# A change to a kernel

A Trainium2 kernel in raw Bass. Each change is traced through the code before it is run; then its result is given, and at the end why.

## The inputs

The reference program's inputs, by name, type and shape:

~~~text
L0_attn_x: float32 [2, 2048, 256]
L0_attn_Wqkv_w: float32 [768, 256]
L0_attn_Wqkv_b: float32 [768]
L0_attn_proj: float32 [24, 16]
L0_attn_out_w: float32 [256, 256]
L0_attn_out_b: float32 [256]
L0_ffn_cn_w1: float32 [256, 256]
L0_ffn_cn_b1: float32 [256]
L0_ffn_cn_w2: float32 [256, 128]
L0_ffn_cn_b2: float32 [128]
L0_ffn_cn_w3: float32 [128, 64]
L0_ffn_cn_b3: float32 [64]
L0_ffn_cn_w4: float32 [64, 1]
L0_ffn_cn_b4: float32 [1]
L0_ffn_gc_w1: float32 [256, 128]
L0_ffn_gc_b1: float32 [128]
L0_ffn_gc_w2: float32 [128, 64]
L0_ffn_gc_b2: float32 [64]
L0_ffn_gc_w3: float32 [64, 1]
L0_ffn_gc_b3: float32 [1]
L0_ffn_adaptive_range: float32 [1]
~~~

## The kernel

This version passes the check below. Parts that the changes do not touch are left out, as marked.

~~~python
from contextlib import ExitStack
from math import sqrt
import concourse.bass as bass
from concourse import mybir
ds = bass.ds
ALU = mybir.AluOpType
ACT = mybir.ActivationFunctionType
F32 = mybir.dt.float32
F16 = mybir.dt.float16
BF16 = mybir.dt.bfloat16
AX_X = mybir.AxisListType.X
P = 128
LN_EPS = 1e-5
FEATURE_EPS = 1e-4
MASKED = -30000.0
D1, D2, D3 = 256, 128, 64
PACKED = {}
for _name, _width in (("w1", 2 * D1), ("w2", 2 * D2), ("w3", D3), ("w4", 1), ("b1", 2), ("b2", 1), ("b3", 1), ("b4", 1),
                      ("g1", 2 * P), ("g2", D3), ("g3", 1), ("gb1", 1), ("gb2", 1), ("gb3", 1), ("rng", 1)):
# ... lines 20 to 26 stand in the diff
    NBLK = BATCH * SEQ // P
    BLK_B = SEQ // P
    HALVES = DM // P
    TILE = 512
    TILES_B = SEQ // TILE
    BLK_T = TILE // P
# ... lines 33 to 37 left out
    with ExitStack() as keep:
        def sb(name, shape, dt, scope=keep):
            return scope.enter_context(nc.sbuf_tensor(name, shape, dt))
        def psum(name, shape, scope, dt=F32):
# ... lines 42 to 46 left out
        ident = sb("ident", [P, P], F32)
# ... lines 48 to 94 left out
        def ffn(name, first, last, stage=None):
            TILES = BATCH * TILES_B
            assert CYCLES == 3 and TILES_B == 4 and BATCH == 2 and MCH == HALVES == 2
            HALF = TILE // 2
# ... lines 99 to 643 left out
        STRIP = 32
        PER_G = P // STRIP
        GROUPS = HEADS // PER_G
        HALF_HEADS = HEADS // 2
        SCALE = DH ** -0.5
        X_SCALE = sqrt(SCALE)
        FSCALE = 4096.0
        UNSCALE = 1.0 / (FSCALE * FSCALE)
        WSCALE = 64.0
        LOCAL_SHARE = 1.0 - SCALE
        assert DH == 16 and FEAT == 24 and GROUPS == 4 and PER_G == 4
        def first_ffn_and_attention():
            with ExitStack() as scope:
                w_v = [sb(f"w_v_{part}", [P, HALVES, DM], F16, scope) for part in ("high", "low")]
                w_qf = [sb(f"w_qf_{part}", [P, HALVES, HEADS * FEAT], F16, scope) for part in ("high", "low")]
                attn_kept = sb("attn_kept", [P, KEPT_COLS], F32, scope)
                w_o = attn_kept[:, 0:HALVES * DM].rearrange("p (k n) -> p k n", k=HALVES)
                b_v, b_o = attn_kept[:, 2 * DM:3 * DM], attn_kept[:, 3 * DM:4 * DM]
# ... lines 662 to 671 stand in the diff
                mask_q = sb("mask_q", [P, P], BF16, scope)
                triangles = sb("triangles", [P, 2, STRIP], BF16, scope)
# ... lines 674 to 681 stand in the diff
                    PARTS_TOKENS = NBLK * P
                    early_blocks = 5 * BLK_T
                    rows = sb("stage_rows", [P, STAGE_COLS], F32, outer)
                    wq_rows = rows[:, 0:HALVES * DM].rearrange("p (i c) -> p i c", i=HALVES)
                    wT = [rows[:, (1 + i) * HALVES * DM:(2 + i) * HALVES * DM].rearrange("p (k n) -> p k n", k=HALVES)
                          for i in range(3)]
# ... lines 688 to 700 stand in the diff
                    ones_sq = sb("ones_sq", [P, P], F32, outer)
                    strip_head = sb("strip_head", [P, PER_G], F32, outer)
                    split = sb("qk_split", [P, 2, 4, HALVES, TILE], F16, outer)
# ... lines 704 to 728 left out
                    def k32(n):
                        return stage["yz"][:, 0, n % 2, :, :]
                    def k_sq(n):
                        return stage["yz"][:, 1, n % 2, :, :]
                    def q32():
                        return stage["yz"][:, 2, 0, :, :]
                    def q_sq():
                        return stage["yz"][:, 2, 1, :, :]
                    def logs_of(n):
                        return (stage["yz"][:, 3, :, :, :] if n % 2 == 0 else stage["y_next"][:, 0:2, :, :])\
                            .rearrange("p a b q -> p (a b) q")
# ... lines 740 to 743 left out
                    def norm_bank():
                        return stage["ps4"][:, 1, :]
                    def log_bank(s):
                        return stage["ps2" if s % 2 == 0 else "ps3"][:, :]
# ... lines 748 to 752 left out
                    def on_sync(sp):
                        sp.dma_start(rows[:, :], attn_rows).then_inc(loaded, 16)
# ... lines 755 to 780 stand in the diff
                        nc.gpsimd.memset(ones_sq[:, :], 1.0).then_inc(blank, 1)
                        pool.wait_ge(blank, 1)
                        selected = [0]
                        def select(view, op, fill, base, pattern, mult):
                            selected[0] += 1
                            nc.gpsimd.affine_select(out=view, in_=view, compare_op=op, fill=fill, base=base,
# ... lines 787 to 794 stand in the diff
                        for r in range(PER_G):
                            strip_rows = slice(r * STRIP, (r + 1) * STRIP)
                            select(ident_strips[strip_rows, :, :], ALU.not_equal, 1.0, 0, [[0, PER_G], [-1, STRIP]], 1)
# ... lines 798 to 806 stand in the diff
                    def low_parts(pool):
                        for n in range(STAGES):
                            for ready, high, source, part in ((k_low_ready, k_high_ready, k32(n), 1), (q_low_ready, q_high_ready, q32(), 3)):
                                pool.wait_ge(high, n + 1)
# ... lines 811 to 831 left out
                    def weights_high(act):
# ... lines 833 to 835 left out
                        for k in range(HALVES):
                            act.wait_ge(feat_product, k + 1)
                            nc.scalar.activation(w_qf[0][:, k, :], stage["ps1"][:, k, 0:HEADS * FEAT], ACT.Copy,
                                                 scale=X_SCALE * WSCALE).then_inc(high_kept, 1)
                    def prepare(dve):
                        dve.wait_ge(loaded, 32)
# ... lines 842 to 857 stand in the diff
                            nc.vector.scalar_tensor_tensor(pair[1][:, :, :], src, scale, pair[0][:, :, :], ALU.mult, ALU.subtract)
                        for k in range(HALVES):
                            dve.wait_ge(high_kept, 3 + k + 1)
                            low = nc.vector.scalar_tensor_tensor(w_qf[1][:, k, :], stage["ps1"][:, k, 0:HEADS * FEAT],
# ... lines 862 to 867 left out
                    def on_tensor(pe):
# ... lines 869 to 890 left out
                        def logs(n):
                            pe.wait_ge(k_sq_ready, n + 1)
                            for i in range(HALVES):
                                for j, (left, right) in enumerate(((lift_k, k32(n)), (lift_sq, k_sq(n)))):
                                    for q in range(2):
# ... lines 896 to 901 left out
                                        if j == 1:
                                            m.then_inc(log_product, 1)
                        def norms(n):
# ... lines 905 to 912 stand in the diff
# ... lines 913 to 946 left out
                    def on_scalar(act):
                        def splits(n, which):
# ... lines 949 to 957 left out
                            if n >= 2:
                                act.wait_ge(split_stored[n % 2], 16 * 12 * (n // 2))
                            nc.scalar.activation(split[:, n % 2, part, :, :], source, ACT.Copy).then_inc(ready, 1)
                        def keep_logs(n):
# ... lines 962 to 971 stand in the diff
# ... lines 972 to 1000 left out
                    def x_lows(dve, n):
                        for pair in range(2):
                            dve.wait_ge(x_high_ready, 2 * n + pair + 1)
                            at = (n * BLK_T + 2 * pair) * P
                            nc.vector.tensor_tensor(x_low[:, :, at:at + 2 * P].rearrange("p h (j c) -> p h j c", j=2),
                                                    stage["ps_turn"][:, pair, :, :].rearrange("p j (h c) -> p h j c", h=HALVES),
                                                    x_high[:, :, at:at + 2 * P].rearrange("p h (j c) -> p h j c", j=2),
# ... lines 1008 to 1014 stand in the diff
# ... lines 1015 to 1076 left out
                def attention_blocks(outer):
                    RING = 4
                    LAST = NBLK - 1
                    ITEMS, ROWS, GS = 4, 2, 2
# ... lines 1081 to 1091 left out
                    def added_until(n):
                        return sum(adds_state(i) for i in range(n + 1))
# ... lines 1094 to 1101 left out
                    with ExitStack() as scope:
                        q_parts = [sb(f"q_{part}", [P, 3, GROUPS, P], F16, scope) for part in ("high", "low")]
# ... lines 1104 to 1106 left out
                        qf_tok = sb("qf_tok", [P, HEADS, FEAT], F32, scope)
                        qf_pad = sb("qf_pad", [P, HEADS, STRIP], F32, scope)
                        qf_max = sb("qf_max", [P, HEADS], F32, scope)
                        g_scale = sb("g_scale", [P, HEADS], F32, scope)
                        log_blk = sb("log_blk", [P, GROUPS, P], F32, scope)
# ... lines 1112 to 1117 left out
                        qf_parts = [sb(f"qf_{part}", [P, 2, GROUPS, P], F16, scope) for part in ("high", "low")]
                        qf_high, qf_low = qf_parts
                        neg_max = sb("neg_max", [P, GROUPS, PER_G], BF16, scope)
                        max_rows = sb("max_rows", [HEADS, P], BF16, scope)
# ... lines 1122 to 1136 left out
                        pairs = [psum(f"pair{i}", [P, 2, 512], scope) for i in range(3)]
# ... lines 1138 to 1144 stand in the diff
                        cleared = S("cleared")
                        qk_loaded = [S(f"qk_loaded{i}") for i in range(3)]
                        vq_product, v_ready, qf_ready = S("vq_product"), S("v_ready"), S("qf_ready")
                        qf_max_ready, qf_shifted, g_scale_ready = S("qf_max_ready"), S("qf_shifted"), S("g_scale_ready")
# ... lines 1149 to 1165 left out
                        def wait(eng, signal, count):
                            if count > 0:
                                eng.wait_ge(signal, count)
# ... lines 1169 to 1172 left out
                        with nc.Block() as block:
# ... lines 1174 to 1206 left out
                            def _(sp):
                                def load_queries_keys(n):
# ... lines 1209 to 1230 stand in the diff
                                            ends = dict(start=(k == 0 and i == 0), stop=(k == HALVES - 1 and i == 2))
                                            nc.tensor.matmul(dst[:, 0, 0:DM], x_part[:, k, n * P:(n + 1) * P], w_v[part][:, k, :],
                                                             **ends)
                                            m = nc.tensor.matmul(dst[:, 1, 0:HEADS * FEAT], x_part[:, k, n * P:(n + 1) * P],
                                                                 w_qf[part][:, k, :], **ends)
                                    m.then_inc(vq_product, 1)
# ... lines 1237 to 1247 left out
                                def query_scores(n, g):
                                    if g == 0:
                                        pe.wait_ge(qk_loaded[n % 3], 48 * (n // 3 + 1))
                                        wait(pe, p_ready, GROUPS * (n - 1))
                                    if g == 1:
                                        pe.wait_ge(qs_max, GROUPS * n + 1)
                                    if g == 2:
                                        wait(pe, f_ready, GROUPS * (n - 1) + 2)
                                    if g == 3:
                                        pe.wait_ge(qs_max, GROUPS * n + 3)
                                    dst = pairs[Q_PAIR[g]]
# ... lines 1259 to 1308 left out
                                def feature_scores(n, g):
                                    if g == 0:
                                        pe.wait_ge(qf_low_ready, n + 1)
# ... lines 1312 to 1321 stand in the diff
                                        pe.wait_ge(f_ready, GROUPS * n + 3)
                                    dst = pairs[F_PAIR[g]]
# ... lines 1324 to 1366 left out
                                def weighted_probs(n, half):
                                    pe.wait_ge(p_ready, GROUPS * n + 2 * half + 2)
                                    if half == 0:
                                        pe.wait_ge(v_ready, n + 1)
                                        wait(pe, local_kept, n)
# ... lines 1372 to 1378 stand in the diff
                                        pe.wait_ge(p_ready, GROUPS * n + 1)
                                    if g == 2:
                                        wait(pe, ctx_parts, 2 * n)
                                        pe.wait_ge(qs_max, GROUPS * min(n + 1, LAST) + 2)
                                    if g == 3:
                                        wait(pe, y_ready, n)
# ... lines 1385 to 1399 stand in the diff
                                        for gi in range(GS):
# ... lines 1401 to 1432 left out
                                for s in range(NBLK + 1):
# ... lines 1434 to 1439 stand in the diff
                                        feature_scores(before, 0)
# ... lines 1441 to 1445 left out
                                    if older >= 0:
# ... lines 1447 to 1454 stand in the diff
                                    if now:
                                        query_scores(s, 2)
# ... lines 1457 to 1476 stand in the diff
                                turn_sums(LAST, SUM_PAIR)
                                pe.wait_ge(f_ready, GROUPS * NBLK)
                                turn_context(LAST, TURN_PAIR)
# ... lines 1480 to 1492 stand in the diff
                                    act.wait_ge(log_loaded, 16 * (n + 1))
                                    for g in range(GROUPS):
                                        a = nc.scalar.activation(log_blk[:, g, :], log_blk[:, g, :], ACT.Exp,
                                                                 bias=neg_kmax[:, n:n + 1, g:g + 1].rearrange("p a b -> p (a b)"))
# ... lines 1497 to 1514 left out
                                def turned_features(n):
                                    act.wait_ge(turned, n + 1)
                                    dst = pairs[TURN_PAIR]
                                    wait(act, state_read, read_until(n - 2))
                                    wait(act, qf_low_ready, n - 1)
                                    nc.scalar.activation(flat(qf32[:, n % 2, :, :]), dst[:, 0, :], ACT.Copy)\
# ... lines 1521 to 1526 stand in the diff
                                        .then_inc(qf_high_ready, 1)
# ... lines 1528 to 1532 left out
                                def probabilities(n, g):
                                    act.wait_ge(ks_product, GROUPS * n + g + 1)
                                    wait(act, local_done, 2 * n - 1 + g // 2)
                                    src = pairs[K_PAIR[g]][:, :, :].rearrange("p b (g s q) -> p (b g) s q", s=2, q=P)
                                    if len(sides(n)) == 2:
                                        nc.scalar.activation(probs[:, g, :, :, :].rearrange("p h s q -> p (h s q)"),
                                                             src.rearrange("p h s q -> p (h s q)"), ACT.Exp)\
                                            .then_inc(p_ready, 1)
                                    else:
                                        nc.scalar.activation(probs[:, g, :, 0, :], src[:, :, 0, :], ACT.Exp)\
# ... lines 1543 to 1549 stand in the diff
                                    act.wait_ge(lift_arg_ready, n + 1)
                                    wait(act, norm_parts, 2 * (n - 2))
                                    nc.scalar.activation(lift_exp[:, n % 3, :], lift_arg[:, :], ACT.Exp)\
                                        .then_inc(lift_exp_ready, 1)
                                def keep_sums(n):
                                    act.wait_ge(local_done, 2 * (n + 1))
                                    wait(act, sums_turned, n)
# ... lines 1557 to 1592 stand in the diff
                                    src = pairs[VALUE_PAIR]
                                    dve.wait_ge(vq_product, n + 1)
                                    wait(dve, qf_pad_ready, n)
                                    nc.vector.scalar_tensor_tensor(
# ... lines 1597 to 1605 stand in the diff
                                                                   src[:, 0, 0:DM].rearrange("p (h d) -> p h d", d=DH), 1.0 / WSCALE,
# ... lines 1607 to 1612 stand in the diff
                                    nc.vector.tensor_tensor(g_scale[:, :], qf_max[:, :],
                                                            g_base[:, n:n + 1, :].rearrange("p a h -> p (a h)"), ALU.add)\
                                        .then_inc(g_scale_ready, 1)
                                def pad_features(n):
                                    dve.wait_ge(qf_exp_ready, n + 1)
                                    wait(dve, turned, n)
                                    nc.vector.tensor_scalar(qf_pad[:, :, 0:FEAT], qf_tok[:, :, :], FEATURE_EPS, FSCALE,
                                                            ALU.add, ALU.mult).then_inc(qf_pad_ready, 1)
                                def maximum(n, g):
                                    half, rows = divmod(g, 2)
                                    dve.wait_ge(qs_product, GROUPS * n + g + 1)
                                    if g == 0:
                                        wait(dve, max_turned, n)
                                        wait(dve, lift_arg_ready, n)
                                    width = P if len(sides(n)) == 1 else WINDOW
                                    nc.vector.tensor_reduce(
                                        neg_max[:, GS * half:GS * (half + 1), ROWS * rows:ROWS * (rows + 1)]
                                        .rearrange("p g b -> p b g"),
                                        pairs[Q_PAIR[g]][:, :, :].rearrange("p b (g k) -> p b g k", g=GS)[:, :, :, 0:width],
                                        AX_X, ALU.max, negate=True).then_inc(qs_max, 1)
                                def lift_argument(n):
                                    dve.wait_ge(qs_max, GROUPS * (n + 1))
                                    dve.wait_ge(g_scale_ready, n + 1)
                                    wait(dve, lift_exp_ready, n)
                                    nc.vector.scalar_tensor_tensor(lift_arg[:, :], flat(neg_max[:, :, :]), -1.0,
                                                                   g_scale[:, :], ALU.mult, ALU.subtract)\
                                        .then_inc(lift_arg_ready, 1)
# ... lines 1640 to 1704 left out
                                for s in range(NBLK + 1):
# ... lines 1706 to 1711 stand in the diff
                                        maximum(s, 1)
                                    if before >= 0:
                                        masked_features(before, 1)
# ... lines 1715 to 1735 stand in the diff
                                normalise(LAST, SUM_PAIR)
# ... lines 1737 to 1746 left out
    def chunks(w):
        return w.reshape(-1, P, w.shape[-1]).transpose(1, 0, 2).reshape(P, -1)
    def column(v, rows=P):
# ... lines 1750 to 1755 left out
    return np.ascontiguousarray(np.concatenate([parts[name] for name in PACKED], axis=1))
def pack_attention(inputs, np):
    wqkv, bqkv, proj, wout, bout = (np.asarray(inputs["L0_attn_" + n], dtype=np.float32)
                                    for n in ("Wqkv_w", "Wqkv_b", "proj", "out_w", "out_b"))
    dm = wqkv.shape[1]
    def chunks(w):
        return w.reshape(-1, P, w.shape[-1]).transpose(1, 0, 2).reshape(P, -1)
    heads = np.zeros((P, P // DH, FEAT), np.float32)
# ... lines 1764 to 1771 stand in the diff
    import numpy as _np
# ... lines 1773 to 1776 left out
    stage, kept = pack_attention(inputs, _np)
# ... lines 1778 to 1788 left out
~~~

## The check

Each version is built for the chip and then run in the instruction-level simulator with its race detector on. The run must end, and the outputs must be finite and agree with the reference within bounds. A version can fail by a data race, a semaphore race, a deadlock, NaN or inf, wrong values, a read of memory that it has not written, or a refusal by the build. The simulator fills memory that was never written with NaN and refuses most reads of bytes that still belong to an earlier tile.

## Change 1, to the kernel above

~~~diff
--- before.py
+++ after.py
@@ -20,7 +20,7 @@
     PACKED[_name] = (sum(w for _, w in PACKED.values()), _width)
 PACKED_COLS = sum(w for _, w in PACKED.values())
 HEADS, DH, FEAT = 16, 16, 24
-STAGE_COLS = 4 * 512 + 8 * FEAT + 4
+STAGE_COLS = 4 * 512 + 8 * FEAT + 128 + 6
 KEPT_COLS = 512 + 256 + 256
 def macaron_kernel(nc, x_in, attn_rows, attn_kept_in, ffn_packed, out):
     BATCH, SEQ, DM = x_in.shape
@@ -662,10 +662,10 @@
                 b_qf = sb("b_qf", [P, HEADS * FEAT], F32, scope)
                 x_parts = xn_ch[:, :, :].bitcast(F16)
                 x_high, x_low = x_parts[:, :, 0:NBLK * P], x_parts[:, :, NBLK * P:2 * NBLK * P]
-                k_dram = nc.dram_tensor("k_strips", (PER_G, 2, DH, GROUPS, NBLK * P), F16, kind="Internal").ap()
-                q_dram = [nc.dram_tensor(f"q_strips_{part}", (PER_G, 2, DH, GROUPS, NBLK * P), F16, kind="Internal").ap()
-                          for part in ("high", "low")]
-                log_k = nc.dram_tensor("log_k", (NBLK, P, GROUPS, P), F32, kind="Internal").ap()
+                STRIPS = (NBLK // BLK_T, PER_G, 2, DH, 2, HALVES, TILE)
+                k_dram = nc.dram_tensor("k_strips", STRIPS, F16, kind="Internal").ap()
+                q_dram = [nc.dram_tensor(f"q_strips_{part}", STRIPS, F16, kind="Internal").ap() for part in ("high", "low")]
+                log_k = nc.dram_tensor("log_k", (NBLK // BLK_T, P, GROUPS, TILE), F32, kind="Internal").ap()
                 neg_kmax = sb("neg_kmax", [P, NBLK, GROUPS], F32, scope)
                 g_base = sb("g_base", [P, NBLK, HEADS], F32, scope)
                 ident16 = sb("ident16", [P, P], BF16, scope)
@@ -674,8 +674,7 @@
                 ident_strips = sb("ident_strips", [P, PER_G, STRIP], BF16, scope)
                 stair_own_l = sb("stair_own_l", [P, P], BF16, scope)
                 stair_prev_l = sb("stair_prev_l", [P, P], BF16, scope)
-                stair_own_r = sb("stair_own_r", [P, HEADS, P], BF16, scope)
-                stair_prev_r = sb("stair_prev_r", [P, HEADS, P], BF16, scope)
+                stair_r = sb("stair_r", [P, HEADS, 2, P], BF16, scope)
                 gmask = sb("gmask", [P, 2, P], BF16, scope)
                 def projections(outer):
                     STAGES = NBLK // BLK_T
@@ -688,13 +687,15 @@
                     at = 4 * HALVES * DM
                     proj_bd = rows[:, at:at + HALF_HEADS * FEAT].rearrange("p (h m) -> p h m", m=FEAT)
                     at += HALF_HEADS * FEAT
-                    bq_col, bk_col = rows[:, at:at + HALVES], rows[:, at + HALVES:at + 2 * HALVES]
+                    bq_col, bq_strips, bk_strips = (rows[:, at + i * HALVES:at + (i + 1) * HALVES] for i in range(3))
+                    at += 3 * HALVES
+                    lift_rows = rows[:, at:at + P].rearrange("p (r m) -> p r m", m=STRIP)
                     w_q = [sb(f"w_q_{part}", [P, HALVES, DM], F16, outer) for part in ("high", "low")]
                     w_k = [sb(f"w_k_{part}", [P, HALVES, DM], F16, outer) for part in ("high", "low")]
                     bq_rep = sb("bq_rep", [P, HALVES, P], F32, outer)
                     bq_scaled = sb("bq_scaled", [P, HALVES], F32, outer)
                     unscale = sb("unscale", [P, 1], F32, outer)
-                    halve = sb("halve", [P, HALF_HEADS, STRIP], F32, outer)
+                    head_ones = sb("head_ones", [P, 2, PER_G], F32, outer)
                     head_sum = sb("head_sum", [P, HALF_HEADS], F32, outer)
                     lift_k = sb("lift_k", [P, PER_G, STRIP], F32, outer)
                     lift_sq = sb("lift_sq", [P, PER_G, STRIP], F32, outer)
@@ -755,26 +756,25 @@
                         sp.dma_start(attn_kept[:, :], attn_kept_in).then_inc(loaded, 16)
                     def stores(sp):
                         for n in range(STAGES):
-                            tokens = slice(n * TILE, (n + 1) * TILE)
                             jobs = ((k_high_ready, 0, k_dram, (0,)), (k_low_ready, 1, k_dram, (1,)),
                                     (q_high_ready, 2, q_dram[0], (0, 1)), (q_low_ready, 3, q_dram[1], (0, 1)))
                             for ready, part, dst, dups in jobs:
                                 sp.wait_ge(ready, n + 1)
                                 for dup in dups:
                                     for q in range(2):
-                                        sp.dma_start(dst[:, dup, :, q::2, tokens], split[q * P // 2:(q + 1) * P // 2, n % 2, part, :, :])\
-                                            .then_inc(split_stored[n % 2], 16)
+                                        sp.dma_start(dst[n, :, dup, :, q, :, :].rearrange("r d i t -> d r (i t)"),
+                                                     split[q * P // 2:(q + 1) * P // 2, n % 2, part, :, :]
+                                                     .rearrange("p i t -> p (i t)")).then_inc(split_stored[n % 2], 16)
                             sp.wait_ge(log_kept, (n + 1) * GROUPS)
-                            sp.dma_start(log_k[n * BLK_T:(n + 1) * BLK_T, :, :, :].rearrange("a p g q -> p g a q"),
-                                         logs_of(n).rearrange("p g (a q) -> p g a q", q=P)).then_inc(log_stored[n % 2], 16)
+                            sp.dma_start(log_k[n, :, :, :], logs_of(n)).then_inc(log_stored[n % 2], 16)
                         for par in range(2):
                             sp.wait_ge(split_stored[par], 16 * 12 * (STAGES // 2))
                             sp.wait_ge(log_stored[par], 16 * (STAGES // 2))
                     def on_gpsimd(pool):
                         zero = [(ident16[:, :], 0.0), (mask_q[:, :], 0.0), (triangles[:, :, :], 0.0), (ident_strips[:, :, :], 0.0),
                                 (stair_own_l[:, :], 1.0), (stair_prev_l[:, :], 1.0),
-                                (stair_own_r[:, :, :], 0.0), (stair_prev_r[:, :, :], 0.0), (gmask[:, 0, :], LOCAL_SHARE),
-                                (gmask[:, 1, :], 1.0), (halve[:, :, :], -SCALE / 2), (strip_head[:, :], 0.0),
+                                (stair_r[:, :, :, :], 0.0), (gmask[:, 0, :], LOCAL_SHARE),
+                                (gmask[:, 1, :], 1.0), (strip_head[:, :], 0.0),
                                 (row_max[:, :], 0.0), (unscale[:, :], 1.0 / WSCALE)]
                         for view, value in zero:
                             nc.gpsimd.memset(view, value)
@@ -787,8 +787,6 @@
                                                     pattern=pattern, channel_multiplier=mult)\
                                 .then_inc(drawn, 1)
                             pool.wait_ge(drawn, selected[0])
-                        select(halve[:, :, :], ALU.is_ge, 0.0, 0, [[-DH, HALF_HEADS], [0, STRIP]], 1)
-                        select(halve[:, :, :], ALU.is_ge, 0.0, DH - 1, [[DH, HALF_HEADS], [0, STRIP]], -1)
                         select(strip_head[:, :], ALU.not_equal, 1.0, 0, [[-STRIP, PER_G]], 1)
                         select(ident16[:, :], ALU.not_equal, 1.0, 0, [[-1, P]], 1)
                         select(mask_q[:, :], ALU.is_ge, MASKED, 0, [[-1, P]], 1)
@@ -798,9 +796,9 @@
                             select(triangles[strip_rows, 0, :], ALU.is_ge, MASKED, 0, [[1, STRIP]], -1)
                             select(triangles[strip_rows, 1, :], ALU.is_ge, MASKED, 0, [[-1, STRIP]], 1)
                         select(stair_own_l[:, :], ALU.is_ge, 0.0, 0, [[1, P]], -1)
-                        select(stair_prev_l[:, :], ALU.is_ge, 0.0, 0, [[-1, P]], 1)
-                        select(stair_own_r[:, :, :], ALU.not_equal, MASKED, -1, [[0, HEADS], [-1, P]], 1)
-                        select(stair_prev_r[:, :, :], ALU.not_equal, MASKED, 1, [[0, HEADS], [-1, P]], 1)
+                        select(stair_prev_l[:, :], ALU.is_ge, 0.0, P - 1, [[-1, P]], -1)
+                        select(stair_r[:, :, 0, :], ALU.not_equal, MASKED, -1, [[0, HEADS], [-1, P]], 1)
+                        select(stair_r[:, :, 1, :], ALU.not_equal, MASKED, -P, [[0, HEADS], [1, P]], 1)
                         select(gmask[:, 0, :], ALU.is_ge, 0.0, 0, [[1, P]], -1)
                         select(gmask[:, 1, :], ALU.is_gt, LOCAL_SHARE, 0, [[1, P]], -1)
                         nc.gpsimd.memset(ident16[0:1, 0:1], 1.0).then_inc(tables, 1)
@@ -842,16 +840,18 @@
                         dve.wait_ge(tables, 1)
                         nc.vector.tensor_copy(bq_rep[:, :, :], bq_col.unsqueeze(2).broadcast_to([P, HALVES, P]))\
                             .then_inc(prepared, 1)
-                        nc.vector.tensor_scalar(bq_scaled[:, :], bq_col, SCALE, None, ALU.mult)
-                        nc.vector.tensor_scalar(head_sum[:, :], halve[:, :, 0:1].rearrange("p h a -> p (h a)"), 1.0 / (SCALE * SCALE),
+                        nc.vector.tensor_scalar(bq_scaled[:, :], bq_strips, SCALE, None, ALU.mult)
+                        nc.vector.tensor_reduce(head_ones[:, :, :], ident.rearrange("p (q d r) -> p q r d", q=2, d=DH),
+                                                AX_X, ALU.add).then_inc(prepared, 1)
+                        dve.wait_ge(prepared, 2)
+                        nc.vector.tensor_scalar(head_sum[:, :], head_ones[:, :, :].rearrange("p q r -> p (q r)"), -0.5 / SCALE,
                                                 None, ALU.mult)
+                        nc.vector.tensor_scalar(lift_k[:, :, :], lift_rows, X_SCALE, None, ALU.mult)
                         for q in range(2):
-                            own, mine = slice(q * P // 2, (q + 1) * P // 2), slice(q * PER_G, (q + 1) * PER_G)
-                            nc.vector.tensor_scalar(lift_k[own, :, 0:FEAT], proj_bd[own, mine, :], X_SCALE, None, ALU.mult)
-                            nc.vector.tensor_scalar(lift_k[own, :, FEAT:STRIP],
-                                                    proj_bd[own, mine, 0:1].broadcast_to([P // 2, PER_G, STRIP - FEAT]),
-                                                    X_SCALE, None, ALU.mult)
-                            nc.vector.tensor_copy(lift_sq[own, :, :], halve[own, mine, :])
+                            own = slice(q * P // 2, (q + 1) * P // 2)
+                            nc.vector.tensor_scalar(lift_sq[own, :, :],
+                                                    head_ones[own, q:q + 1, :].rearrange("p a r -> p (a r)").unsqueeze(2)
+                                                    .broadcast_to([P // 2, PER_G, STRIP]), -SCALE / 2, None, ALU.mult)
                     def weights_low(dve):
                         for i, (pair, src, scale) in enumerate(zip((w_q, w_k, w_v), wT, SCALES)):
                             dve.wait_ge(high_kept, i + 1)
@@ -905,8 +905,9 @@
                             pe.wait_ge(q_sq_ready, n + 1)
                             for j in range(BLK_T):
                                 for i in range(HALVES):
-                                    at = (n * BLK_T + j) * HEADS + i * HALF_HEADS
-                                    m = nc.tensor.matmul(norm_bank()[:, at:at + HALF_HEADS], q_sq()[:, i, j * P:(j + 1) * P],
+                                    at = (n * BLK_T + j) * HEADS
+                                    heads = norm_bank()[:, at:at + HEADS].rearrange("p (q i r) -> p q i r", q=2, i=HALVES)
+                                    m = nc.tensor.matmul(heads[:, :, i, :], q_sq()[:, i, j * P:(j + 1) * P],
                                                          head_sum[:, :], start=True, stop=True)
                             m.then_inc(norm_product, 1)
                         pe.wait_ge(weights_done, 2)
@@ -962,10 +963,11 @@
                             if n >= 2:
                                 act.wait_ge(log_stored[n % 2], 16 * (n // 2))
                                 act.wait_ge(log_max, n - 1)
-                            for g in range(GROUPS):
-                                s = GROUPS * n + g
-                                act.wait_ge(log_product, s + 1)
-                                nc.scalar.activation(logs_of(n)[:, g, :], log_bank(s), ACT.Copy).then_inc(log_kept, 1)
+                            for i in range(HALVES):
+                                for q in range(2):
+                                    s = GROUPS * n + 2 * i + q
+                                    act.wait_ge(log_product, s + 1)
+                                    nc.scalar.activation(logs_of(n)[:, 2 * q + i, :], log_bank(s), ACT.Copy).then_inc(log_kept, 1)
                         for n in range(STAGES + 1):
                             if n < STAGES:
                                 splits(n, 0)
@@ -1008,7 +1010,7 @@
                                                     ALU.subtract).then_inc(x_low_ready, 1)
                     def on_vector(dve):
                         def keep(n, which):
-                            target, bias = ((k32(n), bk_col), (q32(), bq_scaled[:, :]))[which]
+                            target, bias = ((k32(n), bk_strips), (q32(), bq_scaled[:, :]))[which]
                             if which == 0:
                                 count(dve, log_product, GROUPS * (n - 1))
                                 count(dve, k_sq_ready, n - 1)
@@ -1138,7 +1140,7 @@
                         ps_local = psum("ps_local", [P, GROUPS * P], scope)
                         ps_global = psum("ps_global", [P, GROUPS * P], scope)
                         Q_PAIR, K_PAIR, F_PAIR = (0, 0, 2, 2), (1, 1, 0, 0), (2, 2, 1, 1)
-                        SUM_PAIR, VALUE_PAIR, OUT_PAIR, TURN_PAIR, MAX_PAIR = 0, 1, 0, 1, 2
+                        SUM_PAIR, VALUE_PAIR, OUT_PAIR, TURN_PAIR, MAX_PAIR = 0, 2, 0, 1, 2
                         PASSES = ((0, x_high), (1, x_high), (0, x_low))
                         def S(name):
                             return sem("a_" + name, scope)
@@ -1209,22 +1211,32 @@
                                     if n > LAST:
                                         return
                                     wait(sp, ks_product, GROUPS * (n - 2))
-                                    tokens = slice(n * P, (n + 1) * P)
+                                    tile, tokens = n // BLK_T, slice(n % BLK_T * P, (n % BLK_T + 1) * P)
                                     for dst, src in ((k_mix[:, :, n % RING, :], k_dram), (q_high[:, n % 3, :, :], q_dram[0]),
                                                      (q_low[:, n % 3, :, :], q_dram[1])):
-                                        sp.dma_start(dst, src[:, :, :, :, tokens].rearrange("r s d g q -> (r s d) g q"))\
+                                        sp.dma_start(dst, src[tile, :, :, :, :, :, tokens].rearrange("r s d q i t -> (r s d) (q i) t"))\
                                             .then_inc(qk_loaded[n % 3], 16)
-                                load_queries_keys(0)
-                                load_queries_keys(1)
+                                def load_logs(n):
+                                    if n > LAST:
+                                        return
+                                    wait(sp, kf32_ready, n)
+                                    tile, tokens = n // BLK_T, slice(n % BLK_T * P, (n % BLK_T + 1) * P)
+                                    sp.dma_start(log_blk[:, :, :], log_k[tile, :, :, tokens]).then_inc(log_loaded, 16)
+                                for n in range(2):
+                                    load_logs(n)
+                                    load_queries_keys(n)
                                 for n in range(NBLK):
+                                    sp.wait_ge(max_rows_ready, n + 1)
+                                    sp.dma_start(stair_r[0:1, :, :, :], max_rows[:, :].unsqueeze(1).broadcast_to([HEADS, 2, P]))\
+                                        .then_inc(max_placed, 16)
                                     load_queries_keys(n + 2)
-                                    sp.wait_ge(max_rows_ready, n + 1)
-                                    sp.dma_start(stair_own_r[0:1, :, :], max_rows[:, :]).then_inc(max_placed, 16)
-                                    sp.dma_start(stair_prev_r[P - 1:P, :, :], max_rows[:, :]).then_inc(max_placed, 16)
+                                    load_logs(n + 2)
+                                sp.wait_ge(log_loaded, 16 * NBLK)
                             @block.tensor
                             def _(pe):
                                 def values(n):
-                                    wait(pe, p_ready, GROUPS * (n - 1) + 2)
+                                    wait(pe, max_rows_ready, n)
+                                    wait(pe, state_ready, added_until(n - 3))
                                     dst = pairs[VALUE_PAIR]
                                     for k in range(HALVES):
                                         for i, (part, x_part) in enumerate(PASSES):
@@ -1312,10 +1324,10 @@
                                         pe.wait_ge(kf_low_ready, n + 1)
                                         pe.wait_ge(max_rows_ready, n + 1)
                                         wait(pe, state_ready, added_until(n - 2))
+                                        pe.wait_ge(v_ready, min(n + 2, NBLK))
                                     if g == 1:
                                         pe.wait_ge(f_ready, GROUPS * n + 1)
                                     if g == 2:
-                                        pe.wait_ge(v_ready, min(n + 2, NBLK))
                                         pe.wait_ge(p_ready, GROUPS * n + 2)
                                     if g == 3:
                                         pe.wait_ge(kf_tok_ready, min(n + 2, NBLK))
@@ -1372,7 +1384,7 @@
                                     weighted(n, half, ps_local, probs, local_done, False)
                                 def key_scores(n, g):
                                     if g == 0:
-                                        pe.wait_ge(max_placed, 32 * (n + 1))
+                                        pe.wait_ge(max_placed, 16 * (n + 1))
                                         pe.wait_ge(kf_tok_ready, n + 1)
                                         wait(pe, f_ready, GROUPS * n)
                                     if g == 1:
@@ -1385,15 +1397,14 @@
                                         pe.wait_ge(p_ready, GROUPS * n + 3)
                                     dst = pairs[K_PAIR[g]]
                                     half, rows = divmod(g, 2)
-                                    stairs = ((stair_own_l, stair_own_r), (stair_prev_l, stair_prev_r))
+                                    stairs = (stair_own_l, stair_prev_l)
+                                    steps = stair_r[:, :, :, :].rearrange("p (g r) s q -> p g r s q", r=PER_G)
                                     last_side = sides(n)[-1]
                                     for bank in range(ROWS):
                                         for side in sides(n):
-                                            left, right = stairs[side]
-                                            steps = right[:, :, :].rearrange("p (g r) q -> p g r q", r=PER_G)
                                             nc.tensor.matmul(
                                                 dst[:, bank, :].rearrange("p (g s q) -> p g s q", s=2, q=P)[:, :, side, :],
-                                                left[:, :], steps[:, GS * half:GS * (half + 1), ROWS * rows + bank, :],
+                                                stairs[side][:, :], steps[:, GS * half:GS * (half + 1), ROWS * rows + bank, side, :],
                                                 start=(side == 0), stop=False)
                                     for side in sides(n):
                                         at = (n - side) % RING
@@ -1434,6 +1445,7 @@
                                     now, before, older = s <= LAST, s - 1, s - 2
                                     if now:
                                         query_scores(s, 0)
+                                        values(s)
                                     if before >= 0:
                                         state_part(before)
                                         key_scores(before, 0)
@@ -1447,8 +1459,6 @@
                                         pe.wait_ge(qs_max, GROUPS * min(s, LAST) + 2)
                                         wait(pe, p_ready, GROUPS * before if s > LAST else 0)
                                         turn_sums(older, SUM_PAIR)
-                                    if now:
-                                        values(s)
                                     if before >= 0:
                                         weighted_probs(before, 0)
                                         weighted_features(before, 0)
@@ -1457,20 +1467,20 @@
                                     if before >= 0:
                                         key_scores(before, 2)
                                         feature_scores(before, 2)
+                                    if now:
+                                        query_scores(s, 3)
                                     if older >= 0:
                                         pe.wait_ge(p_ready, GROUPS * before + 3)
                                         turn_context(older, OUT_PAIR)
-                                    if older >= 0:
                                         output_product(older, OUT_PAIR)
                                     if now:
                                         turn_features(s)
-                                        query_scores(s, 3)
                                     if before >= 0:
                                         key_scores(before, 3)
-                                        feature_scores(before, 3)
                                     if now:
                                         maxima_state(s)
                                     if before >= 0:
+                                        feature_scores(before, 3)
                                         weighted_probs(before, 1)
                                         weighted_features(before, 1)
                                 pe.wait_ge(p_ready, GROUPS * NBLK)
@@ -1480,13 +1490,6 @@
                                 output_product(LAST, TURN_PAIR)
                             @block.scalar
                             def _(act):
-                                def load_logs(n):
-                                    if n > LAST:
-                                        return
-                                    wait(act, kf32_ready, n)
-                                    act.dma_start(log_blk[:, :, :],
-                                                  log_k[n:n + 1, :, :, :].rearrange("a p g q -> (a p) g q"))\
-                                        .then_inc(log_loaded, 16)
                                 def key_exponentials(n):
                                     if n > LAST:
                                         return
@@ -1521,6 +1524,7 @@
                                         .then_inc(qf32_ready, 1)
                                     wait(act, inc_product, added_until(n - 3))
                                     nc.scalar.activation(kf_tok[:, n % 3, :], dst[:, 1, :], ACT.Copy).then_inc(kf_tok_ready, 1)
+                                def high_features(n):
                                     act.wait_ge(qf32_ready, n + 1)
                                     wait(act, f_product, GROUPS * (n - 1))
                                     nc.scalar.activation(qf_high[:, n % 2, :, :], qf32[:, n % 2, :, :], ACT.Copy)\
@@ -1543,7 +1547,7 @@
                                             .then_inc(p_ready, 1)
                                 def place_maxima(n):
                                     act.wait_ge(max_turned, n + 1)
-                                    wait(act, max_placed, 32 * n)
+                                    wait(act, max_placed, 16 * n)
                                     nc.scalar.activation(max_rows[:, :], pairs[MAX_PAIR][:, 1, :].bitcast(BF16)[0:HEADS, 0:P],
                                                          ACT.Copy).then_inc(max_rows_ready, 1)
                                 def lift(n):
@@ -1557,36 +1561,33 @@
                                     nc.scalar.activation(sums[:, 0, :], ps_local[:, :], ACT.Copy).then_inc(local_kept, 1)
                                     act.wait_ge(global_done, 2 * (n + 1))
                                     nc.scalar.activation(sums[:, 1, :], ps_global[:, :], ACT.Copy).then_inc(global_kept, 1)
-                                load_logs(0)
                                 key_exponentials(0)
                                 high_key_features(0)
-                                load_logs(1)
                                 for s in range(NBLK + 1):
                                     now, before, older = s <= LAST, s - 1, s - 2
                                     if before >= 0:
                                         probabilities(before, 0)
-                                        probabilities(before, 1)
                                     if now:
                                         feature_exponentials(s)
                                     if before >= 0:
+                                        probabilities(before, 1)
                                         probabilities(before, 2)
                                     if older >= 0:
                                         context_turned(older, OUT_PAIR)
                                     if now:
                                         turned_features(s)
+                                        place_maxima(s)
                                     if before >= 0:
                                         probabilities(before, 3)
                                     if now:
-                                        place_maxima(s)
+                                        high_features(s)
                                         lift(s)
                                     if before >= 0:
                                         keep_sums(before)
                                     if now:
                                         key_exponentials(s + 1)
                                         high_key_features(s + 1)
-                                        load_logs(s + 2)
                                 context_turned(LAST, TURN_PAIR)
-                                act.wait_ge(log_loaded, 16 * NBLK)
                             @block.vector
                             def _(dve):
                                 def values(n):
@@ -1597,9 +1598,6 @@
                                         qf_tok[:, :, :], src[:, 1, 0:HEADS * FEAT].rearrange("p (h m) -> p h m", m=FEAT),
                                         1.0 / WSCALE, b_qf[:, :].rearrange("p (h m) -> p h m", m=FEAT), ALU.mult, ALU.add)\
                                         .then_inc(qf_ready, 1)
-                                    dve.wait_ge(qf_ready, n + 1)
-                                    wait(dve, qf_shifted, n)
-                                    nc.vector.tensor_reduce(qf_max[:, :], qf_tok[:, :, :], AX_X, ALU.max).then_inc(qf_max_ready, 1)
                                     wait(dve, local_done, 2 * (n - 2))
                                     wait(dve, global_done, 2 * (n - 2))
                                     nc.vector.scalar_tensor_tensor(v_ext[:, n % RING, :, 0:DH],
@@ -1607,6 +1605,9 @@
                                                                    b_v.rearrange("p (h d) -> p h d", d=DH),
                                                                    ALU.mult, ALU.add)\
                                         .then_inc(v_ready, 1)
+                                    dve.wait_ge(qf_ready, n + 1)
+                                    wait(dve, qf_shifted, n)
+                                    nc.vector.tensor_reduce(qf_max[:, :], qf_tok[:, :, :], AX_X, ALU.max).then_inc(qf_max_ready, 1)
                                 def query_scale(n):
                                     dve.wait_ge(qf_max_ready, n + 1)
                                     wait(dve, lift_arg_ready, n)
@@ -1706,6 +1707,7 @@
                                     now, before, older = s <= LAST, s - 1, s - 2
                                     if now:
                                         maximum(s, 0)
+                                        values(s)
                                     if before >= 0:
                                         masked_features(before, 0)
                                     if now:
@@ -1715,21 +1717,20 @@
                                     if older >= 0:
                                         normalise(older, SUM_PAIR)
                                     if now:
-                                        values(s)
                                         maximum(s, 2)
                                         query_scale(s)
+                                        pad_features(s)
                                     if before >= 0:
                                         masked_features(before, 2)
                                     if now:
-                                        pad_features(s)
+                                        maximum(s, 3)
                                     if older >= 0:
                                         add_output(older, OUT_PAIR)
                                     if now:
-                                        maximum(s, 3)
+                                        lift_argument(s)
                                     if before >= 0:
                                         masked_features(before, 3)
                                     if now:
-                                        lift_argument(s)
                                         add_state(s)
                                     if older >= 0:
                                         statistics(older)
@@ -1764,8 +1765,15 @@
     for j in range(P // DH):
         heads[j * DH:(j + 1) * DH, j, :] = proj.T
     w = [wqkv[i * dm:(i + 1) * dm] for i in range(3)]
-    stage = [chunks(w[0])] + [chunks(part.T) for part in w] + [heads.reshape(P, -1), bqkv[0:dm].reshape(-1, P).T,
-                                                                bqkv[dm:2 * dm].reshape(-1, P).T]
+    i, q, d, r = np.meshgrid(range(2), range(2), range(DH), range(4), indexing="ij")
+    strips = (DH * (4 * (2 * q + i) + r) + d).reshape(-1)
+    lift = np.zeros((2, DH, 4, 4, 32), np.float32)
+    for r in range(4):
+        lift[:, :, r, r, 0:FEAT] = proj.T
+        lift[:, :, r, r, FEAT:] = proj.T[:, 0:1]
+    stage = [chunks(w[0]), chunks(w[0][strips].T), chunks(w[1][strips].T), chunks(w[2].T), heads.reshape(P, -1),
+             bqkv[0:dm].reshape(-1, P).T, bqkv[0:dm][strips].reshape(-1, P).T, bqkv[dm:2 * dm][strips].reshape(-1, P).T,
+             lift.reshape(P, -1)]
     kept = [chunks(wout.T), np.broadcast_to(bqkv[2 * dm:], (P, dm)), np.broadcast_to(bout, (P, dm))]
     return [np.ascontiguousarray(np.concatenate(parts, axis=1)) for parts in (stage, kept)]
 def kernel(**inputs):
~~~

### Trace

1. Hunks in order.
   - `STAGE_COLS` grows to 2374.
   - The DRAM scratch is re-laid by tile.
   - `stair_r` replaces two stair tensors.
   - New views appear on `rows`, and `head_ones` replaces `halve`.
   - The stores and selects are rewritten, and `prepare` computes `head_sum`, `lift_k` and `lift_sq` anew.
   - `norms` writes a strided output, and `keep_logs` permutes groups.
   - Biases come from strip order.
   - `VALUE_PAIR` goes from 1 to 2.
   - Log loads move from scalar to sync, and `max_placed` counts 16 per block.
   - `values` gets new waits and an earlier place. `v_ready` moves from `feature_scores` g 2 to g 0.
   - The loops on tensor, scalar and vector are reordered, and host packing follows.

2. Packing. The host writes 4*512 + 192 + 2 + 2 + 2 + 128 = 2374 columns, which equals `STAGE_COLS`. The views read at 2048 (`proj_bd`), 2240, 2242, 2244, and 2246 (`lift_rows`), in the same order. `strips` lists (i, q, d, r), so partition q*64 + 4d + r of half i carries channel 16*(4*(2q+i)+r)+d. `chunks(w[0])` and `bq_col` stay unpermuted for the feature product, which uses the unpermuted `proj_bd`. Consistent.

3. Does the store walk match? The destination `d r (i t)` has 16*4*1024 elements, and the source has 64 partitions by 1024 with p = 4d + r, so the element order agrees. The load merges (r s d) at strides 65536, 32768, 2048 and (q i) at 1024, 512; both merge. Block 5 reads tile 1, tokens 128 to 255. The log store and load both use `[tile, P, GROUPS, TILE]`.

4. `keep_logs`: s = 4n + 2i + q lands in `logs_of(n)[:, 2*q + i, :]`, which is group g = 2q+i. The increments still rise in the order of s. The vector engine's reader of those logs is left out.

5. `head_ones`: the reduction of `ident` over d gives 1 at (q, r) of each partition. `prepared` reaches 2 before `head_sum` and `lift_sq` read it, so the read-after-write on VectorE has its semaphore. The factor is -0.5/SCALE, equal to the old (-SCALE/2)/SCALE². In `norms`, `heads[:, :, i, :]` puts column (q, r) at 8q + 4i + r, the right head. Whether `ident.rearrange` on a handle and the two-dimension output against an 8-column operand are accepted cannot be seen from the printed lines.

6. Stairs. New prev left is 1 where 127 - j - p >= 0, and the right is MASKED where q = 128 - p. Substituting p' = 127 - p gives the old pair. Row 0 of the right is zero and row 0 of both lefts is all ones, so one DMA into `stair_r[0:1, ...]` serves both sides. The source repeats through a zero step, which the Trainium skill's DMA page permits for a source. Counts: 16 per block, waits 16*(n+1) and 16*n. Can the DMA for block n overwrite row 0 while `key_scores(n-1, 3)` reads it? It waits `max_rows_ready, n + 1`, which follows `max_turned`, raised by `maxima_state(n)` after `key_scores(before, 3)` on the tensor queue. Matmuls complete in program order, so the row is free.

7. Sync queue. `load_logs(1)` waits `kf32_ready` 1, which needs log load 0, already issued. At trip n, `load_logs(n+2)` waits `kf32_ready` n+2, from scalar step n, whose `key_exponentials(n+1)` needs load n+1, issued a trip earlier. At n = LAST nothing more loads. No cycle, and only one log load is outstanding at a time.

8. Pair 2 now has the users `values`, F(·,0), F(·,1), Q(·,2), Q(·,3) and maxima. What protects the write by `values(n)`? `wait(pe, max_rows_ready, n)` covers the bank read by `place_maxima(n-1)`, and `state_ready` at `added_until(n - 3)` matches the count that `feature_scores(n-1, 0)` uses in the same step. The write is covered.

9. What protects the read of `values(n)` on the vector engine? It reads `src[:, 1, 0:HEADS * FEAT]` and then `src[:, 0, 0:DM]`, that is both banks of pair 2, and raises `v_ready` with the second read.
   - Middle step s = 5: the next writer of pair 2 is `feature_scores(4, 0)`, which waits `v_ready, min(n + 2, NBLK)` = 6, raised by `values(5)`. Ordered. Q(5,2) comes later on the same queue.
   - Last step s = NBLK: no `values`; the wait is NBLK, already met.
   - First step s = 0: `before` is -1, so no `feature_scores` runs and its `v_ready` wait is absent. The next writer of pair 2 is `query_scores(0, 2)`, since `Q_PAIR` is (0, 0, 2, 2).

10. What orders `query_scores(0, 2)` after that read? Its g == 2 branch is wholly printed: `wait(pe, f_ready, GROUPS * (n - 1) + 2)`, a count of -2, and the helper skips counts that are not positive. The tensor queue before it holds Q(0,0), `values(0)` and, by the shape of the five omitted loop lines, Q(0,1). Q(0,1) waits `qs_max` for 1, raised by `maximum(0, 0)`. The vector loop runs `maximum(s, 0)` and then `values(s)`, so that signal comes before the reads of pair 2, not after. Q(0,3) waits `qs_max` 3, but that stands after Q(0,2).

11. Could timing hide it? The vector engine begins `values(0)` once `vq_product` is 1 and `maximum(0, 0)` is done. The tensor engine needs the same maximum for Q(0,1) and then runs straight into Q(0,2). Vector work on 384 and then 256 PSUM columns competes with those matmuls. In any case nothing orders them, so a race detector needs no luck. The Trainium skill's PSUM page makes a TensorE write with a VectorE read in one bank and quadrant a collision even at disjoint columns.

12. Did the earlier arrangement have the same gap? With pair 1, the next writer at step 0 was `turn_features(0)`, the features' turn; `qf_pad_ready` comes after `v_ready` on the vector queue, though the wait that uses it is in lines left out. Moving the values to pair 2 put Q(0,2) in that place, with only an `f_ready` wait that is void at n = 0.

13. Remaining reorders, briefly. `pad_features(s)` before `masked_features(before, 2)` needs `feature_exponentials(s)`, which scalar runs after `probabilities(before, 0)`; no cycle is visible. `place_maxima(s)` before `probabilities(before, 3)` needs `maxima_state(s)`, whose `key_scores(before, 3)` waits only `p_ready` 4·before + 3. `feature_scores(before, 3)` waits `kf_tok_ready`, raised in `turned_features(s)` earlier on scalar. Pair 1 at K(·,0) is held by `kf_tok_ready` and `f_ready`.

14. Weighing: the layout work and the stairs agree. The fault met first is at step 0 of the attention loop: `query_scores(0, 2)` writes both banks of pair 2 while the vector engine's `values(0)` may still read them, with no semaphore between. It is expected to be reported as a data race. The residual doubt lies in the unprinted lines and the builder's shape rules.

Verdict before the run: it fails with a data race (chance of passing: 8 in 100).

### Result

The version failed with a data race.

~~~text
PsumBankConflict: PSUM bank conflict (core 0): DVE READ(pair2) and the earlier PE WRITE(pair2) both use PSUM bank 4, partitions 0-31, and nothing orders them: the earlier instruction is PE instruction #776 and engine DVE is only synchronized with PE instructions through #769.
Prior Instruction I-3913 :  PE Matmult out=[dt.float32@pair2_set:[[1024, 128], [256, 2], [1, 128]]] in=[dt.bfloat16@mask_q_set:[[128, 128], [0, 2], [1, 128]], dt.bfloat16@ident16_set:[[128, 128], [1, 128]]] start_tensor_calc=True stop_tensor_calc=False tile_size=(128, 128) tile_position=(0, 0) 
Current Instruction I-19017 : DVE TensorScalarPtr out=[dt.float32@v_ext_set:[[2048, 128], [32, 16], [1, 16]]] in=[dt.float32@pair2_set:[[1024, 128], [1, 256]], 0.015625, dt.float32@attn_kept_set+512:[[1024, 128], [1, 256]]] op0=AluOpType.mult reverse0=False op1=AluOpType.add reverse1=False apply_transpose=False is_tensor_scalar_addr=False is_scalar_tensor_tensor=True is_tensor_tensor_scan=False negate_second_output=False  update:S[a_v_ready]++1
~~~

## Trying a fix

Steps 9 and 10 of the trace found this fault. Earlier PE instruction #776 writes `pair2` with `mask_q` and `ident16`, as `query_scores(0, 2)` likely does; DVE, synchronized through #769, reads bank 4 into `v_ext`. The repair waits on `v_ready`. `pad_features(s)` likewise precedes `masked_features(before, 2)`, so `turn_features(s)` likely needs `f_ready`.

~~~diff
--- before.py
+++ after.py
@@ -1266,4 +1266,5 @@
                                     if g == 2:
                                         wait(pe, f_ready, GROUPS * (n - 1) + 2)
+                                        pe.wait_ge(v_ready, n + 1)
                                     if g == 3:
                                         pe.wait_ge(qs_max, GROUPS * n + 3)
@@ -1475,4 +1476,5 @@
                                         output_product(older, OUT_PAIR)
                                     if now:
+                                        wait(pe, f_ready, GROUPS * before + 3)
                                         turn_features(s)
                                     if before >= 0:
~~~

`v_ready` at n + 1 follows both reads in `values(n)`, whose matmuls stand before Q(n,2), so the wait orders the write and no cycle is visible. The `f_ready` wait holds pair 1 until `masked_features(before, 2)` has read it, and its count of -1 at step 0 is skipped. Neither wait adds a semaphore. The main risk is a later fault in this large reordering or in the new layout, since the run stopped at block 0. Chance of passing: 66 in 100.

The patched version passed the check.

The pass confirms the `v_ready` wait, which cures the reported fault; the patched version was not run on a chip. The `f_ready` wait was a guess at the left-out lines of `turn_features`: no run reported a race on pair 1 or tested that hunk alone. It cannot have cured the reported fault, because at step 0 its count is -1 and the helper skips it. `F_PAIR[2]` and `TURN_PAIR` are both 1, so the turn may write pair 1 only after `masked_features(before, 2)` has read it. Whether a left-out wait already orders the two, which would make this one redundant, cannot be seen from the printed lines.

## Why change 1 failed

The rule is the Trainium skill's PSUM page's: two engines on one bank and quadrant must be ordered, by bank and not by address. On a chip an overlap could give `PSUM_COLLISION` with wrong reads, and a write that lands first replaces part of the value product. Before the change the values used pair 1, which `Q_PAIR` never names, so `query_scores(0, 2)` could not reach them.

The trace in hindsight. The forecast was right. Step 10 decided it, after step 9 had isolated block 0. The printed code contradicts one word of step 13: `key_scores(before, 3)` does not wait only `p_ready`, since its g == 3 branch also has `wait(pe, y_ready, n)`. The verdict does not rest on it.

Step 10 took the place of Q(0,1) from omitted lines, step 12 left the old `qf_pad_ready` wait unseen, and step 6 took `max_turned` to be raised in `maxima_state`, which is not printed. Step 5's doubt about the `ident` view and the 8-column operand is settled as far as the build and simulator go: the program was built and ran, and the patched version passes. Step 11's doubt about timing is settled too: in the simulated order the PE write came before the DVE read.

To carry over. When a PSUM product moves to another bank pair, find the next writer of that pair at the first trip separately: a guard carried by an earlier block's work is absent there, and a wait with a non-positive count orders nothing.
